# A change to a kernel

A Trainium2 kernel in raw Bass. Each change is traced through the code before it is run; then its result is given, and at the end why.

## The reference

~~~python
import numpy as np
import jax
import jax.numpy as jnp
def _softmax(x, axis=-1):
    return jax.nn.softmax(x, axis=axis)
def _gelu(x):
    return jax.nn.gelu(x, approximate=True)
def _silu(x):
    return jax.nn.silu(x)
def _sigmoid(x):
    return jax.nn.sigmoid(x)
def _layernorm(x, axis=-1, eps=1e-05):
    m = jnp.mean(x, axis=axis, keepdims=True)
    v = jnp.var(x, axis=axis, keepdims=True)
    return (x - m) / jnp.sqrt(v + eps)
def _scatter_add(tgt, idx, src, axis=0):
    return tgt.at[idx].add(src)
def _segment_sum(src, seg, n):
    return jax.ops.segment_sum(src, seg, n)
kernel_name = 'mk_adj_ffn_d1_adj_r2_af7ca8'
def setup_inputs(seed: int=0):
    np.random.seed(seed)
    _w = jnp.asarray
    def _rec_inputs():
        import jax
        import jax.numpy as jnp
        _gk = jax.random.key(seed)
        x = 7.22e-05 + 1 * jax.random.normal(jax.random.fold_in(_gk, 1), (16, 512, 128), jnp.float32)
        _w = (1.0 + jnp.arange(512, dtype=jnp.float32)) ** (-0.5)
        _w = _w / _w.mean()
        _pij = jnp.clip(0.00390625 * _w[:, None] * _w[None, :], 0.0, 1.0)
        _a = jax.random.uniform(jax.random.fold_in(_gk, 2), (16, 512, 512)) < _pij
        adj = _a.astype(jnp.int32)
        return (x, adj)
    x, adj = _rec_inputs()
    def _L0_gnn_setup():
        import jax, jax.numpy as jnp
        import numpy as np
        B, N, IN_F, OUT_F = (32, 512, 128, 128)
        ALPHA = 0.2
        NEG_INF = -9000000000000000.0
        key = jax.random.key(seed)
        k1, k2, k3, k4 = jax.random.split(key, 4)
        h = jax.random.normal(k1, (B, N, IN_F), dtype=jnp.float32)
        adj = jax.random.randint(k2, (B, N, N), 0, 2, dtype=jnp.int32)
        W = jax.random.normal(k3, (OUT_F, IN_F), dtype=jnp.float32) * 0.05
        a = jax.random.normal(k4, (1, 2 * OUT_F), dtype=jnp.float32) * 0.05
        return {'h': h, 'adj': adj, 'W': W, 'a': a}
    _L0_gnn_all = _L0_gnn_setup()
    _L0_gnn_in = {k: v for k, v in _L0_gnn_all.items() if k in ('W', 'a')}
    del _L0_gnn_all
    def _L0_ffn_setup():
        import math
        import jax, jax.numpy as jnp
        import numpy as np
        CAPACITY_FACTOR = 1.25
        TOP_K = 2
        LN_EPS = 1e-05
        def _layer_norm(x, gamma, beta):
            mu = jnp.mean(x, axis=-1, keepdims=True)
            var = jnp.var(x, axis=-1, keepdims=True)
            return (x - mu) * jax.lax.rsqrt(var + LN_EPS) * gamma + beta
        key = jax.random.key(seed)
        ks = jax.random.split(key, 4)
        B, S, D, F, E = (8, 2048, 128, 256, 8)
        x = jax.random.normal(ks[0], (B, S, D), dtype=jnp.float32)
        Wr = jax.random.normal(ks[1], (D, E), dtype=jnp.float32) / np.sqrt(D)
        br = jnp.zeros((E,), jnp.float32)
        W1 = jax.random.normal(ks[2], (E, D, F), dtype=jnp.float32) / np.sqrt(D)
        b1 = jnp.zeros((E, F), jnp.float32)
        W2 = jax.random.normal(ks[3], (E, F, D), dtype=jnp.float32) / np.sqrt(F)
        b2 = jnp.zeros((E, D), jnp.float32)
        gamma = jnp.ones((D,), jnp.float32)
        beta = jnp.zeros((D,), jnp.float32)
        return {'x': x, 'Wr': Wr, 'br': br, 'W1': W1, 'b1': b1, 'W2': W2, 'b2': b2, 'gamma': gamma, 'beta': beta}
    _L0_ffn_all = _L0_ffn_setup()
    _L0_ffn_in = {k: v for k, v in _L0_ffn_all.items() if k in ('Wr', 'br', 'W1', 'b1', 'W2', 'b2', 'gamma', 'beta')}
    del _L0_ffn_all
    return {'x': x, 'adj': adj, 'L0_gnn_W': _L0_gnn_in['W'], 'L0_gnn_a': _L0_gnn_in['a'], 'L0_ffn_Wr': _L0_ffn_in['Wr'], 'L0_ffn_br': _L0_ffn_in['br'], 'L0_ffn_W1': _L0_ffn_in['W1'], 'L0_ffn_b1': _L0_ffn_in['b1'], 'L0_ffn_W2': _L0_ffn_in['W2'], 'L0_ffn_b2': _L0_ffn_in['b2'], 'L0_ffn_gamma': _L0_ffn_in['gamma'], 'L0_ffn_beta': _L0_ffn_in['beta']}
def reference(x, adj, L0_gnn_W, L0_gnn_a, L0_ffn_Wr, L0_ffn_br, L0_ffn_W1, L0_ffn_b1, L0_ffn_W2, L0_ffn_b2, L0_ffn_gamma, L0_ffn_beta):
    import jax
    import jax.numpy as jnp
    def _L0_gnn_ref(h, adj, W, a):
        import jax, jax.numpy as jnp
        import numpy as np
        B, N, IN_F, OUT_F = (32, 512, 128, 128)
        ALPHA = 0.2
        NEG_INF = -9000000000000000.0
        Wh = jnp.einsum('bni,oi->bno', h, W)
        a1 = a[0, :OUT_F]
        a2 = a[0, OUT_F:]
        si = Wh @ a1
        sj = Wh @ a2
        e = jax.nn.leaky_relu(si[:, :, None] + sj[:, None, :], negative_slope=ALPHA)
        attention = jnp.where(adj > 0, e, NEG_INF)
        attention = jax.nn.softmax(attention, axis=-1)
        h_prime = jnp.einsum('bij,bjo->bio', attention, Wh)
        return jax.nn.elu(h_prime)
    def _L0_ffn_ref(x, Wr, br, W1, b1, W2, b2, gamma, beta):
        import math
        import jax, jax.numpy as jnp
        import numpy as np
        CAPACITY_FACTOR = 1.25
        TOP_K = 2
        LN_EPS = 1e-05
        def _layer_norm(x, gamma, beta):
            mu = jnp.mean(x, axis=-1, keepdims=True)
            var = jnp.var(x, axis=-1, keepdims=True)
            return (x - mu) * jax.lax.rsqrt(var + LN_EPS) * gamma + beta
        B, S, D = x.shape
        E = Wr.shape[1]
        N = B * S
        K = TOP_K
        logits = jnp.mean(x, axis=1) @ Wr + br
        routing_weights = jax.nn.softmax(logits, axis=-1)
        capacity = float(math.ceil(N * CAPACITY_FACTOR / E))
        expected_loads = routing_weights.sum(axis=0) * (N / B)
        scale = jnp.where(expected_loads > capacity, capacity / expected_loads, 1.0)
        routing_weights = jax.nn.softmax(routing_weights * scale, axis=-1)
        rw_tok = jnp.broadcast_to(routing_weights[:, None, :], (B, S, E)).reshape(N, E)
        top_w, top_i = jax.lax.top_k(rw_tok, K)
        top_w = jax.nn.softmax(top_w, axis=-1)
        xf = x.reshape(N, D)
        h = jax.nn.gelu(jnp.einsum('nd,edf->enf', xf, W1) + b1[:, None, :], approximate=False)
        y = jnp.einsum('enf,efd->end', h, W2) + b2[:, None, :]
        w_dense = jnp.zeros((N, E), x.dtype).at[jnp.arange(N)[:, None], top_i].add(top_w)
        out = jnp.einsum('ne,end->nd', w_dense, y).reshape(B, S, D)
        out = _layer_norm(out + x, gamma, beta)
        return out
    x = x + _L0_gnn_ref(_layernorm(x, axis=-1), adj, L0_gnn_W, L0_gnn_a)
    x = x + _L0_ffn_ref(_layernorm(x, axis=-1), L0_ffn_Wr, L0_ffn_br, L0_ffn_W1, L0_ffn_b1, L0_ffn_W2, L0_ffn_b2, L0_ffn_gamma, L0_ffn_beta)
    return x
_drawn_inputs = setup_inputs
def setup_inputs(seed=0):
    import zlib
    import numpy as np
    out = dict(_drawn_inputs(seed))
    spreads = {'L0_ffn_br': (0.0, 0.1),
     'L0_ffn_b1': (0.0, 0.381),
     'L0_ffn_b2': (0.0, 0.28),
     'L0_ffn_gamma': (1.0, 0.2),
     'L0_ffn_beta': (0.0, 0.1)}
    factors = {}
    for name, (base, spread) in spreads.items():
        noise = np.random.default_rng([zlib.crc32(name.encode()), seed]).standard_normal(out[name].shape)
        drawn = base * np.exp(spread * noise) if base else spread * noise
        out[name] = jnp.asarray(drawn.astype(out[name].dtype))
    for name, factor in factors.items():
        out[name] = (out[name] * factor).astype(out[name].dtype)
    return out
~~~

## The kernel

This version passes the check below. Parts that the changes do not touch are left out, as marked.

~~~python
from contextlib import ExitStack
import concourse.bass as bass
from concourse import mybir
F32 = mybir.dt.float32
F32R = mybir.dt.float32r
BF16 = mybir.dt.bfloat16
I32 = mybir.dt.int32
U32 = mybir.dt.uint32
ALU = mybir.AluOpType
ACT = mybir.ActivationFunctionType
AX_X = mybir.AxisListType.X
P = 128
# ... lines 13 to 16 left out
TOP_K = 2
def gat_moe_kernel(nc, x, adj, gnn_w, gnn_a, w_router, b_router, w1, b1, w2, b2, gamma, beta, out):
    B, N, D = x.shape
    E, _, F = w1.shape
    T = N // P
    FC = F // P
    KC = TOP_K * FC
# ... lines 24 to 30 left out
    with ExitStack() as ctx:
        def sb(name, shape, dt=F32):
            return ctx.enter_context(nc.sbuf_tensor(name, shape, dt))
        def psum(name, shape, dt=F32):
            return ctx.enter_context(nc.psum_tensor(name, shape, dt))
        def sem(name):
            return ctx.enter_context(nc.semaphore(name))
# ... lines 38 to 43 left out
        idle_in = sb("idle_in", [P, N], BF16)
# ... lines 45 to 82 left out
        wr_sb = sb("wr_sb", [P, E])
        br_sb = sb("br_sb", [B, E])
        b1_sb = sb("b1_sb", [E, F])
        b2_sb = sb("b2_sb", [E, D])
        expert_iota = sb("expert_iota", [B, E])
        r_logit = sb("r_logit", [B, E])
        r_scaled = sb("r_scaled", [B, E])
        r_exp = sb("r_exp", [B, E])
        r_weight = sb("r_weight", [B, E])
        r_scale = sb("r_scale", [B, E])
# ... lines 93 to 95 left out
        top_idx = sb("top_idx", [B, 8], U32)
        top_idxf = sb("top_idxf", [B, 8])
        top_w = sb("top_w", [B, 4])
        onehot = sb("onehot", [B, TOP_K, E])
        w_diag = sb("w_diag", [B, B, TOP_K])
        onehot_t = sb("onehot_t", [E, B, TOP_K])
        w_dense_t = sb("w_dense_t", [E, B])
        top_exp = sb("top_exp", [B, 2])
        r_neg = sb("r_neg", [B, 1])
        gate_bc = sb("gate_bc", [P, B * TOP_K])
# ... lines 106 to 112 stand in the diff
            def early(name, shape, dt=F32):
                return attention.enter_context(nc.sbuf_tensor(name, shape, dt))
# ... lines 115 to 117 left out
            h_exp = early("h_exp", [P, T * D])
            x1_part = early("x1_part", [P, T * D])
# ... lines 120 to 126 stand in the diff
                 for buf in (logit, prob_t) for q in range(T)]
        zs, zn, out_sb, zg = spare[0:2], spare[2:4], spare[4:6], spare[6]
# ... lines 129 to 132 left out
        lt_ps = [banks[:, 4, :], banks[:, 5, :]]
# ... lines 134 to 137 left out
        hid_ps = [banks[:, i, :] for i in range(4)]
# ... lines 139 to 177 left out
        s_x2t_ps = sem("x2_transposed")
        s_x2t = sem("x2t_ready")
        s_rps = sem("router_psum")
        s_rdve = sem("router_vector")
        s_ract = sem("router_scalar")
# ... lines 183 to 198 stand in the diff
        s_hid_ps = sem("hidden_in_psum")
        s_hid = sem("hidden_ready")
# ... lines 201 to 216 left out
        s_store = [sem("out_stored0"), sem("out_stored1")]
        router_steps = {}
# ... lines 219 to 226 stand in the diff
            def load_x(b):
                if b >= 4:
                    sp.wait_ge(s_x[b % 4], 16 * (b // 4))
                sp.dma_start(x_all[:, b, :].rearrange("p (t d) -> p t d", t=T), x_dram[b]).then_inc(s_x[b % 4], 16)
            def load_small():
                sp.dma_start(beta_less_one[:], beta.rearrange("(a d) -> a d", a=1).to_broadcast([P, D])).then_inc(s_gb, 16)
                sp.dma_start(gamma_bc[:], gamma.rearrange("(a d) -> a d", a=1).to_broadcast([P, D])).then_inc(s_gb, 16)
                sp.dma_start(wr_sb[:], w_router).then_inc(s_rw, 16)
                sp.dma_start(br_sb[:], b_router.rearrange("(a e) -> a e", a=1).to_broadcast([B, E])).then_inc(s_rw, 16)
                sp.dma_start(b1_sb[:], b1).then_inc(s_rw, 16)
                sp.dma_start(b2_sb[:], b2).then_inc(s_rw, 16)
            sp.dma_start(gnn_w_sb[:], gnn_w).then_inc(s_gw, 16)
            sp.dma_start(a_src[:], gnn_a[0:1, 0:D].rearrange("a d -> d a")).then_inc(s_gw, 16)
            sp.dma_start(a_dst[:], gnn_a[0:1, D:2 * D].rearrange("a d -> d a")).then_inc(s_gw, 16)
            load_x(0)
            load_x(1)
            sp.wait_ge(s_adj[0], 16)
            load_x(2)
            load_x(3)
            for b in range(4, B):
# ... lines 247 to 262 stand in the diff
                    sp.wait_ge(s_w2, TOP_K * (b - 1))
# ... lines 264 to 280 stand in the diff
                    sp.wait_ge(s_o, b + 1)
                    sp.dma_start(out_dram[b], out_sb[par].rearrange("p (t d) -> p t d", t=T)).then_inc(s_store[par], 16)
            sp.wait_ge(s_o, B - 1)
            sp.dma_start(out_dram[END], out_sb[0].rearrange("p (t d) -> p t d", t=T)).then_inc(s_store[0], 16)
            for t in range(T):
                sp.wait_ge(s_o_last, t + 1)
                sp.dma_start(out_dram[B - 1, :, t, :], out_sb[1][:, t * D:(t + 1) * D]).then_inc(s_out_last, 16)
            sp.wait_ge(s_out_last, 16 * T)
            sp.wait_ge(s_store[0], 16 * (B // 2))
            sp.wait_ge(s_store[1], 16 * (B // 2 - 1))
        @block.gpsimd
        def _(pool):
# ... lines 293 to 297 left out
            nc.gpsimd.iota(expert_iota[:], pattern=[[1, E]], base=0, channel_multiplier=0,
# ... lines 299 to 304 left out
            def norms(b):
                first, second = b < B, 0 <= b - NORM_LAG <= END
# ... lines 307 to 333 left out
            def scale_x2(b):
# ... lines 335 to 338 left out
                for t in range(T):
# ... lines 340 to 350 stand in the diff
                nc.gpsimd.tensor_scalar(veps2[:, pair], mv2[:, pair, 1], LN_EPS, 1.0, ALU.add, ALU.mult).then_inc(s_n2e, 1)
                pool.wait_ge(s_n2e, 1 + 2 * i)
                nc.gpsimd.tensor_tensor(rstd2[:, pair], veps2[:, pair], minus_half[:, pair], ALU.pow).then_inc(s_n2e, 1)
            def step(n):
                if 0 <= n + 3 <= END + NORM_LAG:
                    norms(n + 3)
                if 0 <= n - 2 <= END:
# ... lines 358 to 365 left out
            norms(2)
# ... lines 367 to 374 stand in the diff
            pool.wait_ge(s_gb, 32)
# ... lines 376 to 390 stand in the diff
                if b >= 1:
# ... lines 392 to 400 left out
                nc.gpsimd.tensor_tensor(nb3[par][:], nm3[:], rstd3[par][:], ALU.mult).then_inc(s_pch3, 1)
# ... lines 402 to 407 stand in the diff
            pool.wait_ge(s_pch3, 4 * (B - 1))
# ... lines 409 to 417 left out
        def _(dve):
            nc.vector.memset(idle_in[:], 1.0).then_inc(s_dconst, 1)
# ... lines 420 to 427 left out
            nc.vector.tensor_scalar(gnn_w_centred[:], gnn_w_sb[:], w_mean[:, 0:1], None, ALU.subtract).then_inc(s_centre, 1)
            def stats1(b):
                dve.wait_ge(s_x[b % 4], 16 * (b // 4) + 16)
                if b >= 2:
                    dve.wait_ge(s_norm, 2 * (b - 1))
                for t in range(0, T, 2):
                    nc.vector.bn_stats(bn12[b % 2][:, 0, t:t + 2, :].rearrange("p t k -> p (t k)"),
                                       x_all[:, b, t * D:(t + 2) * D].rearrange("p (t d) -> p d t", t=2)).then_inc(s_bn1, 1)
            def make_mask(b):
                dve.wait_ge(s_adj[b % 2], 16 * (b // 2) + 16)
                nc.vector.tensor_scalar(mask[:], adj_sb[b % 2][:], 0.0, -MASKED, ALU.is_le, ALU.mult).then_inc(s_mask, 1)
            def masked_max(b, t):
                if t == 0:
                    dve.wait_ge(s_mask, b + 1)
                    dve.wait_ge(s_dst, b + 1)
                nc.vector.tensor_tensor_reduce(out=masked_dst[b % 2][:, t, :], in0=mask[:, t, :], in1=dst_ps, scale=1.0,
                                               scalar=-3e38, op0=ALU.add, op1=ALU.max,
                                               accum_out=dst_max[:, t:t + 1]).then_inc(s_md, 1)
            def shift_max(b):
                dve.wait_ge(s_md, T * b + T)
                nc.vector.tensor_tensor(z_max[:], whx[b % 3][:, :, 1], dst_max[:], ALU.add).then_inc(s_shift, 1)
            def shift_row(b):
                dve.wait_ge(s_shift, 4 * b + 1)
                nc.vector.scalar_tensor_tensor(out=row_max[:], in0=z_max[:], scalar=ALPHA, in1=z_max[:], op0=ALU.mult,
                                               op1=ALU.max).then_inc(s_shift, 1)
            def shift_low(b):
                dve.wait_ge(s_shift, 4 * b + 2)
                if b >= 1:
                    dve.wait_ge(s_leaky, T * b)
                nc.vector.scalar_tensor_tensor(out=shift_neg[:], in0=whx[b % 3][:, :, 1], scalar=ALPHA, in1=row_max[:],
                                               op0=ALU.mult, op1=ALU.subtract).then_inc(s_shift, 1)
            def shift_high(b):
                dve.wait_ge(s_shift, 4 * b + 2)
                nc.vector.tensor_tensor(shift_pos[b % 2][:], whx[b % 3][:, :, 1], row_max[:], ALU.subtract).then_inc(s_shift, 1)
            def logits(b, t):
                if t == 0:
                    dve.wait_ge(s_shift, 4 * b + 4)
                dve.wait_ge(s_leaky, T * b + t + 1)
                if b >= 1:
                    dve.wait_ge(s_lt, T * (b - 1) + t + 1)
                nc.vector.scalar_tensor_tensor(out=logit[:, t, :], in0=masked_dst[b % 2][:, t, :],
                                               scalar=shift_pos[b % 2][:, t:t + 1], in1=leaky[:, t, :],
                                               op0=ALU.add, op1=ALU.max).then_inc(s_logit, 1)
            def invert_sums(b):
                if b >= 1:
                    dve.wait_ge(s_hatt, T * b)
                dve.wait_ge(s_av, T * b + T)
                nc.vector.reciprocal(inv_sum[:], av_ps[:, :, D]).then_inc(s_inv, 1)
            def residual_pos(b):
                dve.wait_ge(s_hatt, T * b + T)
                nc.vector.scalar_tensor_tensor(out=x1_part[:], in0=h_att[:].rearrange("p t d -> p (t d)"), scalar=0.0,
                                               in1=x_all[:, b, :], op0=ALU.max, op1=ALU.add).then_inc(s_x1p, 1)
# ... lines 480 to 491 left out
            def scale_x2_last(t):
                tile = slice(t * D, (t + 1) * D)
                dve.wait_ge(s_n2e, 2 + 2 * (t // 2))
                nc.vector.tensor_scalar(x_all[:, B - 1, tile], x1_all[:, B - 1, tile], mv2[:, t, 0:1], rstd2[:, t:t + 1],
                                        ALU.subtract, ALU.mult).then_inc(s_x2e, 1)
            def step(n):
# ... lines 498 to 513 left out
                if 0 <= n - 1 <= END:
                    invert_sums(n - 1)
                if 0 <= n + 1 <= B - 1:
                    masked_max(n + 1, 1)
                if 0 <= n <= B - 1:
                    logits(n, 2)
                if 0 <= n + 1 <= B - 1:
                    masked_max(n + 1, 2)
                if 0 <= n <= B - 1:
                    logits(n, 3)
                if 0 <= n + 1 <= B - 1:
                    masked_max(n + 1, 3)
                if 0 <= n - 1 <= END:
                    residual_pos(n - 1)
                if 0 <= n + 1 <= B - 1:
                    shift_max(n + 1)
                if 0 <= n + 2 <= B - 1:
                    make_mask(n + 2)
                if 0 <= n + 1 <= B - 1:
                    shift_row(n + 1)
            stats1(0)
            stats1(1)
            make_mask(0)
            for t in range(T):
                masked_max(0, t)
            shift_max(0)
# ... lines 540 to 551 stand in the diff
            masked_max(1, 2)
# ... lines 553 to 562 stand in the diff
                    dve.wait_ge(s_hid_ps, KC * (b - 1))
                dve.wait_ge(s_hi, b + 1)
                nc.vector.tensor_tensor(x2t_lo[par][:], x2t_all[:, b, :], x2t_hi[par][:].bitcast(F32),
                                        ALU.subtract).then_inc(s_x2lo, 1)
# ... lines 567 to 572 left out
            def residual_pos_tile(t):
                b, tile = B - 1, slice(t * D, (t + 1) * D)
# ... lines 575 to 577 left out
            def residual_neg_tile(t):
                b, tile = B - 1, slice(t * D, (t + 1) * D)
# ... lines 580 to 583 left out
            def stats_tile(t):
                b, tile = B - 1, slice(t * D, (t + 1) * D)
# ... lines 586 to 641 left out
            link(nc.vector.reciprocal(r_scale[:], r2_ps[0:B, 0:E]))
# ... lines 643 to 645 left out
            nc.vector.max_index(top_idx[:], top_val[:], r_scaled[:]).then_inc(s_idx, 1)
# ... lines 647 to 649 left out
            link(nc.vector.tensor_copy(top_idxf[:], top_idx[:]))
            for k in range(TOP_K):
# ... lines 652 to 656 left out
            link(nc.vector.tensor_scalar(top_w[:, 0:1], top_exp[:, 1:2], 1.0, r_s2[:, 3:4], ALU.subtract, ALU.mult))
            router_steps["difference"] = rc[0]
            dve.wait_ge(s_rps, 4)
            link(nc.vector.tensor_copy(onehot_t[:], r_ps[0:E, 0:TOP_K * B].rearrange("e (k b) -> e b k", k=TOP_K)))
# ... lines 661 to 664 left out
            link(nc.vector.tensor_tensor(top_w[:, 3:4], top_w[:, 2:3], top_w[:, 1:2], ALU.mult))
# ... lines 666 to 671 stand in the diff
            dve.wait_ge(s_rps, 6)
            link(nc.vector.tensor_copy(gate_bc[:], r_ps[:, 64:64 + B * TOP_K]))
            router_steps["spread"] = rc[0]
            link(nc.vector.tensor_tensor(onehot_t[:], onehot_t[:],
                                         gate_bc[0:E].rearrange("e (b k) -> e b k", k=TOP_K), ALU.mult))
            link(nc.vector.tensor_tensor(w_dense_t[:], onehot_t[:, :, 0], onehot_t[:, :, 1], ALU.add))
            router_steps["dense"] = rc[0]
            dve.wait_ge(s_rps, 7)
# ... lines 680 to 687 stand in the diff
            def add_beta(b):
# ... lines 689 to 713 left out
            def scale_gamma(b):
                par = b % 2
                dve.wait_ge(s_zn, T * b + T)
                if b >= 1:
                    dve.wait_ge(s_o, b)
                nc.vector.tensor_tensor(zg.rearrange("p (t d) -> p t d", t=T), zn[par].rearrange("p (t d) -> p t d", t=T),
                                        gamma_bc[:].unsqueeze(1).to_broadcast([P, T, D]), ALU.mult).then_inc(s_zg, 1)
            def finish(b):
                par = b % 2
                if b >= 2:
                    dve.wait_ge(s_store[par], 16 * (b // 2))
                dve.wait_ge(s_zg, b + 1)
                dve.wait_ge(s_x1b, b + 1)
                nc.vector.tensor_tensor(out_sb[par], zg, x1_all[:, b, :], ALU.add).then_inc(s_o, 1)
            dve.wait_ge(s_gb, 32)
            dve.wait_ge(s_x2, T * END)
# ... lines 730 to 737 stand in the diff
            add_b2(1)
            def step2(n):
# ... lines 740 to 745 left out
                if 0 <= n + 3 <= B - 1:
# ... lines 747 to 752 stand in the diff
                    scale_gamma(n - 1)
                if 0 <= n - 1 <= END - 1:
                    finish(n - 1)
            for n in range(B - 2):
                step2(n)
            def gamma_tile(t):
                par, tile = 1, slice(t * D, (t + 1) * D)
                nc.vector.scalar_tensor_tensor(out=zn[par][:, tile], in0=last_y_ps[t], scalar=mv3[par][:, t, 0:1],
                                               in1=gamma_bc[:], op0=ALU.subtract, op1=ALU.mult).then_inc(s_zg_last, 1)
            def out_tile(t):
                b, par, tile = B - 1, 1, slice(t * D, (t + 1) * D)
# ... lines 764 to 771 left out
            def last_stats(t):
                b, par = B - 1, (B - 1) % 2
                if t == 0:
                    dve.wait_ge(s_mv3, T * (B - 1))
                    dve.wait_ge(s_pch3, 4 * (b - 1))
                dve.wait_ge(s_y_last, t + 1)
# ... lines 778 to 791 stand in the diff
            gamma_tile(1)
            finish(END)
            last_stats(2)
# ... lines 795 to 797 left out
            last_stats(3)
# ... lines 799 to 804 left out
        def _(act):
            def copy_xnt(b):
                act.wait_ge(s_xt_ps, b + 1)
                if b >= 1:
                    act.wait_ge(s_wh_ps, b)
                nc.scalar.copy(xnt[:], tr_ps).then_inc(s_xt, 1)
            def copy_wh(b):
                act.wait_ge(s_wh_ps, b + 1)
                if b < 3:
                    act.wait_ge(s_dconst, 5)
                else:
                    act.wait_ge(s_av, T * (b - 2))
                    act.wait_ge(s_shift, 4 * (b - 2))
                act.wait_ge(s_norm, 2 * b + 2)
                for t in range(T):
                    nc.scalar.activation(whx[b % 3][:, t, 0:D + 2], wh_ps[:, t, 0:D + 2], ACT.Copy,
                                         scale=rstd12[b % 4][:, 0, t:t + 1]).then_inc(s_wh, 1)
            def leaky_part(b, t):
                if t == 0:
                    act.wait_ge(s_shift, 4 * b + 3)
                if b >= 1:
                    act.wait_ge(s_logit, T * (b - 1) + t + 1)
                nc.scalar.activation(leaky[:, t, :], masked_dst[b % 2][:, t, :], ACT.Identity,
                                     bias=shift_neg[:, t:t + 1], scale=ALPHA).then_inc(s_leaky, 1)
# ... lines 829 to 852 left out
            def probs(b, t):
                act.wait_ge(s_lt, T * b + t + 1)
                if b >= 1:
                    act.wait_ge(s_av, T * (b - 1) + t + 1)
                nc.scalar.activation(prob_t[:, t, :], lt_ps[t % 2], ACT.Exp).then_inc(s_prob, 1)
            def copy_x2t(b):
                act.wait_ge(s_x2t_ps, b + 1)
                nc.scalar.activation(x2t_all[:, b, :], tr_ps, ACT.Copy, accum_out=x2_sum[:, b:b + 1]).then_inc(s_x2t, 1)
            def scale_x2_before_last():
                b, c = END, END + NORM_LAG
                act.wait_ge(s_x1, b + 1)
                act.wait_ge(s_n2, 2 * b + 2)
                for t in range(T):
# ... lines 866 to 875 stand in the diff
                if 0 <= n <= B - 1:
                    probs(n, 1)
                if 0 <= n - 1 <= END:
                    exp_h(n - 1)
                if 0 <= n + 2 <= B - 1:
                    copy_wh(n + 2)
                if 0 <= n <= B - 1:
                    probs(n, 2)
                if 0 <= n <= B - 1:
                    probs(n, 3)
                if 0 <= n + 1 <= B - 1:
                    leaky_part(n + 1, 0)
                if 0 <= n + 1 <= B - 1:
                    leaky_part(n + 1, 1)
                if 0 <= n - 2 <= END:
                    copy_x2t(n - 2)
                if 0 <= n + 1 <= B - 1:
                    leaky_part(n + 1, 2)
                if 0 <= n + 1 <= B - 1:
                    leaky_part(n + 1, 3)
                if 0 <= n + 3 <= B - 1:
                    copy_xnt(n + 3)
                if 0 <= n + 1 <= B - 1:
                    probs(n + 1, 0)
            def split_hi(b):
                par = b % 2
                if b >= 2:
                    act.wait_ge(s_hid_ps, KC * (b - 1))
                nc.scalar.copy(x2t_hi[par][:], x2t_all[:, b, :]).then_inc(s_hi, 1)
            copy_xnt(0)
            act.wait_ge(s_prep_ps, 1)
            nc.scalar.copy(wh_weights[:], dst_ps[:, 0:D + 2]).then_inc(s_prep, 1)
            copy_wh(0)
            copy_xnt(1)
            copy_wh(1)
            for t in range(T):
# ... lines 912 to 921 stand in the diff
            probs(B - 1, 2)
# ... lines 923 to 931 stand in the diff
            split_hi(0)
# ... lines 933 to 935 left out
                                 accum_out=r_s1[:, 2:3]).then_inc(s_ract, 1)
# ... lines 937 to 945 stand in the diff
            nc.scalar.activation(top_exp[:], top_val[:, 0:TOP_K], ACT.Exp, bias=r_neg[:]).then_inc(s_ract, 1)
# ... lines 947 to 950 left out
            def norm_z(b):
# ... lines 952 to 955 left out
                for t in range(T):
                    tile = slice(t * D, (t + 1) * D)
                    nc.scalar.activation(zn[par][:, tile], zs[par][:, tile], ACT.Identity, bias=nb3[par][:, t:t + 1],
                                         scale=rstd3[par][:, t:t + 1]).then_inc(s_zn, 1)
            def apply_gelu(b):
                par = b % 2
                if b >= 2:
                    act.wait_ge(s_y, b - 1)
# ... lines 964 to 971 stand in the diff
                if b >= 2:
                    act.wait_ge(s_y, b - 1)
                for k in range(TOP_K):
                    nc.scalar.activation(w2s[par][:, k], w2r[par][:, k], ACT.Copy,
                                         scale=gate_bc[:, b * TOP_K + k:b * TOP_K + k + 1]).then_inc(s_w2, 1)
            act.wait_ge(s_rdve, router_steps["selected"])
            apply_gelu(0)
# ... lines 979 to 987 stand in the diff
                    scale_w2(n + 1)
                if 0 <= n - 1 <= END - 1:
# ... lines 990 to 1004 stand in the diff
                if b >= 1:
# ... lines 1006 to 1010 left out
            def project(b):
                pe.wait_ge(s_xt, b + 1)
                if b >= 1:
                    pe.wait_ge(s_wh, T * b)
                for t in range(T):
                    last = nc.tensor.matmul(wh_ps[:, t, 0:D + 2], xnt[:, t * P:(t + 1) * P], wh_weights[:],
                                            start=True, stop=True)
                last.then_inc(s_wh_ps, 1)
# ... lines 1019 to 1026 left out
            def transpose_x2(b):
                if b == B - 1:
                    pe.wait_ge(s_x2e, T)
                elif b == END:
# ... lines 1031 to 1038 left out
                last.then_inc(s_x2t_ps, 1)
# ... lines 1040 to 1086 left out
            keep_busy(8)
# ... lines 1088 to 1096 left out
            project(0)
            keep_busy(5)
            spread_dst(0)
            transpose_x(1)
            keep_busy(2)
            project(1)
# ... lines 1103 to 1112 stand in the diff
            attend(0, 1)
            spread_dst(2)
# ... lines 1115 to 1127 left out
            def stay_warm(times):
                for _ in range(times):
                    nc.tensor.matmul(lt_ps[0], mask[:, 0, 0:P], mask[:, 1, :], start=True, stop=True)
            transpose_x2(B - 3)
            stay_warm(WARM[0])
            transpose_x2(B - 2)
            stay_warm(WARM[1])
# ... lines 1135 to 1143 left out
            nc.tensor.matmul(r_ps[0:B, 0:E], x2_sum[:], wr_sb[:], start=True, stop=True).then_inc(s_rps, 1)
            transpose_x2(B - 1)
            stay_warm(WARM[2])
            pe.wait_ge(s_rdve, router_steps["weighted"])
            nc.tensor.matmul(r2_ps[0:B, 0:E], ones[0:B, 0:B], r_weight[:], start=True, stop=True).then_inc(s_rps, 1)
            stay_warm(WARM[3])
            pe.wait_ge(s_rdve, router_steps["onehot"])
            for k in range(TOP_K):
                last = nc.tensor.transpose(r_ps[0:E, 16 * k:16 * k + B], onehot[:, k, :], ident[0:B, 0:B])
            last.then_inc(s_rps, 1)
            def select_b1():
                pe.wait_ge(s_rdve, router_steps["transposed"])
                oh = onehot_t[:].rearrange("e b k -> e (b k)")
                for c in range(FC):
                    last = nc.tensor.matmul(r2_ps[:, 64 + c * B * TOP_K:64 + (c + 1) * B * TOP_K],
                                            b1_sb[:, c * P:(c + 1) * P], oh, start=True, stop=True)
                last.then_inc(s_rps, 1)
            def spread_gates():
                pe.wait_ge(s_rdve, router_steps["gated"])
                nc.tensor.matmul(r_ps[:, 64:64 + B * TOP_K], ones[0:B, :], w_diag[:].rearrange("b c k -> b (c k)"),
                                 start=True, stop=True).then_inc(s_rps, 1)
# ... lines 1165 to 1190 stand in the diff
                pe.wait_ge(s_w2, TOP_K * b + TOP_K)
                if b >= 2:
                    pe.wait_ge(s_z, b - 1)
                for t in range(T):
                    for kc in range(KC):
                        last = nc.tensor.matmul(y_ps[par][:, t * D:(t + 1) * D], hidden[par][:, kc, t * P:(t + 1) * P],
                                                w2s[par][:, kc // FC, kc % FC, :], start=(kc == 0), stop=(kc == KC - 1))
# ... lines 1198 to 1200 left out
            def last_out_part():
# ... lines 1202 to 1207 left out
                pe.wait_ge(s_hid, KC * b + 1)
                last_residual(3)
                pe.wait_ge(s_w2, TOP_K * b + TOP_K)
                pe.wait_ge(s_hid, KC * b + KC)
                for t in range(T):
                    for kc in range(KC):
                        last = nc.tensor.matmul(last_y_ps[t], hidden[par][:, kc, t * P:(t + 1) * P],
# ... lines 1215 to 1230 stand in the diff
_OUTS = [((16, 512, 128), 'float32')]
def kernel(**inputs):
# ... lines 1233 to 1242 left out
    for i, (shape, dtype) in enumerate(_OUTS):
# ... lines 1244 to 1248 left out
~~~

## The check

Each version is built for the chip and then run in the instruction-level simulator with its race detector on. The run must end, and the outputs must be finite and agree with the reference within bounds. A version can fail by a data race, a semaphore race, a deadlock, NaN or inf, wrong values, a read of memory that it has not written, or a refusal by the build. The simulator fills memory that was never written with NaN and refuses most reads of bytes that still belong to an earlier tile. The race detector takes semaphore waits and drains, with what follows from them, as order. Queue order serves between TensorE's matmuls and transposes, except in the row-tile case below; on another engine it does not order a compute instruction's write after an earlier compute instruction's read, whatever the distance. It also counts as data races, when nothing orders them, two engines on one PSUM bank and 32-partition quadrant, reads included; two matmuls from different row tiles of one tiling mode into one bank and quadrant; and two Pool instructions in which different Q7 cores both read or both write the same 16 partitions, the cores being counted from each operand's start partition. A wait on an engine's compute instruction covers its earlier compute instructions. Most reads of SBUF or PSUM bytes last written under another tensor's name are refused, padding included.

## Change 1, to the kernel above

~~~diff
--- before.py
+++ after.py
@@ -106,7 +106,8 @@
         b1_sel = sb("b1_sel", [P, FC, B * TOP_K])
         b2_rows = sb("b2_rows", [B, D])
         b2_spread = nc.dram_tensor("b2_spread", [B, D], F32, kind="Internal")
-        w1_parts = sb("w1_parts", [P, E, 2, F], F32R)
+        w1_all = sb("w1_all", [P, E, F])
+        w1_raw = [sb(f"w1_raw{i}", [P, TOP_K, F]) for i in range(3)]
         w2r = [sb(f"w2r{i}", [P, TOP_K, FC, D]) for i in range(2)]
         w2s = [sb(f"w2s{i}", [P, TOP_K, FC, D]) for i in range(2)]
         with ExitStack() as attention:
@@ -120,7 +121,7 @@
         b2_mix = sb("b2_mix", [P, B, D])
         x2t_hi = [sb(f"x2t_hi{i}", [P, N], F32R) for i in range(2)]
         x2t_lo = [sb(f"x2t_lo{i}", [P, N], F32R) for i in range(2)]
-        w1_pair = [sb(f"w1_pair{i}", [P, TOP_K, 2, F], F32R) for i in range(2)]
+        w1_pair = [sb(f"w1_pair{i}", [P, TOP_K, 2, F], F32R) for i in range(3)]
         masked_dst = [masked_even, masked_odd]
         hidden = [masked_even, leaky]
         spare = [buf[:].rearrange("p t (u n) -> p (t u) n", u=N // P)[:, q * T:(q + 1) * T, :].rearrange("p t d -> p (t d)")
@@ -183,16 +184,16 @@
         s_idx = sem("top_idx_ready")
         s_b2_row = sem("b2_rows_ready")
         s_b2_out = sem("b2_rows_spread")
-        s_b2mix = [sem("b2_mix_loaded0"), sem("b2_mix_loaded1")]
+        s_b2mix = [sem(f"b2_mix_loaded{i}") for i in range(3)]
         s_n2e = sem("norm2_end_chain")
-        s_pick = [sem("first_w1_copied0"), sem("first_w1_copied1")]
+        s_pick = sem("first_w1_copied")
         s_x1b = sem("x1b_ready")
         s_x2e = sem("x2_last_tiles")
         s_x2f = sem("x2_before_last_ready")
         s_w1raw = sem("w1_raw_loaded")
         s_w1hi = sem("w1_high_parts_ready")
         s_w1lo = sem("w1_low_parts_ready")
-        s_w1 = [sem("w1_loaded0"), sem("w1_loaded1")]
+        s_w1 = [sem(f"w1_loaded{i}") for i in range(3)]
         s_w2r = [sem("w2_loaded0"), sem("w2_loaded1")]
         s_hi = sem("x2t_high_part_ready")
         s_x2lo = sem("x2t_low_part_ready")
@@ -219,8 +220,8 @@
         END = B - 2
         NORM_LAG = 5
         PAIRS = T // 2
-        WARM = (6, 2, 2, 7)
-        B2_FIRST = 4
+        WARM = (11, 3, 2, 7)
+        B2_PARTS = (0, 2, 5, B)
         block = ctx.enter_context(nc.Block())
         @block.sync
         def _(sp):
@@ -247,16 +248,15 @@
                 sp.wait_ge(s_mask, b - 3)
                 load_x(b)
                 if b == 5:
-                    sp.dma_start(w1_parts[:, :, 1, :].bitcast(F32), w1.rearrange("e p f -> p e f")).then_inc(s_w1raw, 16)
+                    sp.dma_start(w1_all[:], w1.rearrange("e p f -> p e f")).then_inc(s_w1raw, 16)
                 if b == 7:
                     load_small()
             def load_w1(b):
-                par = b % 2
-                if b >= 2:
-                    sp.wait_ge(s_hid_ps, KC * (b - 1))
+                if b >= 3:
+                    sp.wait_ge(s_w1lo, b - 2)
                 for k in range(TOP_K):
                     e = sp.value_load(top_idx[b:b + 1, k:k + 1], min_val=0, max_val=E - 1)
-                    sp.dma_start(w1_pair[par][:, k].bitcast(F32), w1_parts[:, e].bitcast(F32)).then_inc(s_w1[par], 16)
+                    sp.dma_start(w1_raw[b % 3][:, k, :], w1[e]).then_inc(s_w1[b % 3], 16)
             def load_w2(b):
                 par = b % 2
                 if b >= 2:
@@ -264,17 +264,15 @@
                 for k in range(TOP_K):
                     e = sp.value_load(top_idx[b:b + 1, k:k + 1], min_val=0, max_val=E - 1)
                     sp.dma_start(w2r[par][:, k, :, :], w2[e].rearrange("(c p) d -> p c d", p=P)).then_inc(s_w2r[par], 16)
-            sp.wait_ge(s_w1lo, 4)
-            sp.wait_ge(s_x2t_ps, B)
             sp.wait_ge(s_idx, 1)
             load_w1(1)
             load_w2(0)
+            load_w1(2)
             load_w2(1)
-            load_w1(2)
-            load_w2(2)
             for n in range(B):
-                if 1 <= n < B - 2:
-                    load_w1(n + 2)
+                if n + 3 < B:
+                    load_w1(n + 3)
+                if n + 2 < B:
                     load_w2(n + 2)
                 if n >= 2:
                     b, par = n - 2, n % 2
@@ -340,11 +338,6 @@
                     tile = slice(t * D, (t + 1) * D)
                     nc.gpsimd.tensor_scalar(x_all[:, b, tile], x1_all[:, b, tile], rstd12[c % 4][:, 1, t:t + 1],
                                             nb2[c % 2][:, t:t + 1], ALU.mult, ALU.add).then_inc(s_x2, 1)
-            def split_w1_lo(part):
-                es = slice(part * E // 4, (part + 1) * E // 4)
-                pool.wait_ge(s_w1hi, part + 1)
-                nc.gpsimd.tensor_tensor(w1_parts[:, es, 1, :], w1_parts[:, es, 1, :].bitcast(F32),
-                                        w1_parts[:, es, 0, :].bitcast(F32), ALU.subtract).then_inc(s_w1lo, 1)
             def norm2_last_pair(i):
                 pair = slice(2 * i, 2 * i + 2)
                 pool.wait_ge(s_mv2, 2 * i + 2)
@@ -367,8 +360,6 @@
             load_adj(3)
             for n in range(B):
                 step(n)
-                if 5 <= n < 9:
-                    split_w1_lo(n - 5)
             norms(END + NORM_LAG)
             for i in range(PAIRS):
                 norm2_last_pair(i)
@@ -376,15 +367,19 @@
             nc.gpsimd.tensor_scalar(beta_less_one[:], beta_less_one[:], -1.0, 1.0, ALU.add, ALU.mult).then_inc(s_const, 1)
             pool.wait_ge(s_const, 4)
             pool.wait_ge(s_idx, 1)
-            e = pool.value_load(top_idx[0:1, 1:2], min_val=0, max_val=E - 1)
-            pool.wait_ge(s_w1lo, 4)
-            nc.gpsimd.tensor_copy(w1_pair[0][:, 1], w1_parts[:, e]).then_inc(s_pick[1], 1)
+            pool.wait_ge(s_w1raw, 16)
+            for k in range(TOP_K):
+                e = pool.value_load(top_idx[0:1, k:k + 1], min_val=0, max_val=E - 1)
+                nc.gpsimd.tensor_copy(w1_raw[0][:, k, :], w1_all[:, e]).then_inc(s_pick, 1)
             pool.wait_ge(s_b2_row, 1)
             nc.gpsimd.dma_start(b2_spread[:, :], b2_rows[:]).then_inc(s_b2_out, 16)
             pool.wait_ge(s_b2_out, 16)
-            for i, part in enumerate((slice(0, B2_FIRST), slice(B2_FIRST, B))):
+            def load_b2(i):
+                part = slice(B2_PARTS[i], B2_PARTS[i + 1])
                 nc.gpsimd.dma_start(b2_mix[:, part, :], b2_spread[part, :].rearrange("(a b) d -> a b d", a=1).to_broadcast(
                     [P, part.stop - part.start, D])).then_inc(s_b2mix[i], 16)
+            load_b2(0)
+            load_b2(1)
             def norm3(b):
                 par = b % 2
                 base = 4 * b
@@ -402,6 +397,8 @@
             def step2(n):
                 if 0 <= n <= B - 1:
                     norm3(n)
+                if n == 0:
+                    load_b2(2)
             for n in range(B - 1):
                 step2(n)
             b, par = B - 1, (B - 1) % 2
@@ -540,12 +537,10 @@
             shift_row(0)
             shift_low(0)
             shift_high(0)
+            stats1(2)
             make_mask(1)
-            stats1(2)
-            stats1(3)
-            stats1(4)
+            logits(0, 0)
             masked_max(1, 0)
-            logits(0, 0)
             logits(0, 1)
             masked_max(1, 1)
             logits(0, 2)
@@ -553,10 +548,36 @@
             logits(0, 3)
             masked_max(1, 3)
             shift_max(1)
+            stats1(3)
+            shift_row(1)
+            shift_low(1)
+            shift_high(1)
             make_mask(2)
-            shift_row(1)
-            for n in range(1, B):
+            stats1(4)
+            stats1(5)
+            masked_max(2, 0)
+            logits(1, 0)
+            logits(1, 1)
+            invert_sums(0)
+            masked_max(2, 1)
+            logits(1, 2)
+            masked_max(2, 2)
+            logits(1, 3)
+            masked_max(2, 3)
+            residual_pos(0)
+            shift_max(2)
+            make_mask(3)
+            shift_row(2)
+            for n in range(2, B):
                 step(n)
+            def split_w1_lo(b):
+                if b == 0:
+                    dve.wait_ge(s_pick, TOP_K)
+                if b >= 3:
+                    dve.wait_ge(s_hid_ps, KC * (b - 2))
+                dve.wait_ge(s_w1hi, b + TOP_K)
+                nc.vector.tensor_tensor(w1_pair[b % 3][:, :, 1, :], w1_raw[b % 3][:],
+                                        w1_pair[b % 3][:, :, 0, :].bitcast(F32), ALU.subtract).then_inc(s_w1lo, 1)
             def split_x2t_lo(b):
                 par = b % 2
                 if b >= 2:
@@ -666,6 +687,7 @@
             for k in range(TOP_K):
                 link(nc.vector.tensor_scalar(w_diag[:, :, k], ident[0:B, 0:B], top_w[:, 2 + k:3 + k], None, ALU.mult))
             router_steps["gated"] = rc[0]
+            split_w1_lo(0)
             dve.wait_ge(s_rps, 5)
             link(nc.vector.tensor_copy(b1_sel[:], r2_ps[:, 64:64 + FC * B * TOP_K].rearrange("p (c n) -> p c n", c=FC)))
             router_steps["selected"] = rc[0]
@@ -680,8 +702,8 @@
             nc.vector.tensor_copy(b2_rows[:], r2_ps[0:B, 128:128 + D]).then_inc(s_b2_row, 1)
             def add_b2(b):
                 par = b % 2
-                if b == B2_FIRST:
-                    dve.wait_ge(s_b2mix[1], 16)
+                if b in B2_PARTS[1:3]:
+                    dve.wait_ge(s_b2mix[B2_PARTS.index(b)], 16)
                 nc.vector.tensor_tensor(x_all[:, b, :].rearrange("p (t d) -> p t d", t=T),
                                         x_all[:, b, :].rearrange("p (t d) -> p t d", t=T),
                                         b2_mix[:, b, :].unsqueeze(1).to_broadcast([P, T, D]), ALU.add).then_inc(s_x2b, 1)
@@ -730,8 +752,10 @@
             dve.wait_ge(s_x2f, T)
             dve.wait_ge(s_const, 4)
             add_beta(0)
+            split_w1_lo(1)
             add_beta(1)
             split_x2t_lo(2)
+            split_w1_lo(2)
             dve.wait_ge(s_b2mix[0], 16)
             dve.wait_ge(s_x2t_ps, B)
             add_b2(0)
@@ -747,6 +771,8 @@
                     split_x2t_lo(n + 3)
                 if 0 <= n <= B - 1:
                     aggregate3(n)
+                if 0 <= n + 3 <= B - 1:
+                    split_w1_lo(n + 3)
                 if 0 <= n + 2 <= B - 1:
                     add_b2(n + 2)
                 if 0 <= n - 1 <= END - 1:
@@ -778,14 +804,14 @@
                 nc.vector.bn_stats(bn3[:, t, :], last_y_ps[t]).then_inc(s_bn3_last, 1)
                 dve.wait_ge(s_bn3_last, t + 1)
                 nc.vector.bn_aggr(mv3[par][:, t, :], bn3[:, t, :]).then_inc(s_mv3_last, 1)
+            scale_gamma(END - 1)
+            finish(END - 1)
             sum_z(END)
             stats3(END)
             aggregate3(END)
-            scale_gamma(END - 1)
-            finish(END - 1)
             last_stats(0)
+            last_stats(1)
             scale_gamma(END)
-            last_stats(1)
             dve.wait_ge(s_zg, END)
             dve.wait_ge(s_mv3_last, 2)
             gamma_tile(0)
@@ -866,10 +892,6 @@
                     tile = slice(t * D, (t + 1) * D)
                     nc.scalar.activation(x_all[:, b, tile], x1_all[:, b, tile], ACT.Identity, bias=nb2[c % 2][:, t:t + 1],
                                          scale=rstd12[c % 4][:, 1, t:t + 1]).then_inc(s_x2f, 1)
-            def split_w1_hi(part):
-                es = slice(part * E // 4, (part + 1) * E // 4)
-                act.wait_ge(s_w1raw, 16)
-                nc.scalar.copy(w1_parts[:, es, 0, :], w1_parts[:, es, 1, :].bitcast(F32)).then_inc(s_w1hi, 1)
             def step(n):
                 if 0 <= n - 1 <= END:
                     normalize(n - 1)
@@ -912,10 +934,16 @@
                 leaky_part(0, t)
             copy_xnt(2)
             probs(0, 0)
-            for n in range(B - 1):
+            copy_wh(2)
+            probs(0, 1)
+            probs(0, 2)
+            probs(0, 3)
+            for t in range(T):
+                leaky_part(1, t)
+            copy_xnt(3)
+            probs(1, 0)
+            for n in range(1, B - 1):
                 step(n)
-                if 4 <= n < 8:
-                    split_w1_hi(n - 4)
             normalize(B - 2)
             probs(B - 1, 1)
             exp_h(B - 2)
@@ -923,9 +951,9 @@
             probs(B - 1, 3)
             last_normalize(0)
             last_normalize(1)
-            copy_x2t(B - 3)
             last_normalize(2)
             last_normalize(3)
+            copy_x2t(B - 3)
             scale_x2_before_last()
             copy_x2t(B - 2)
             act.wait_ge(s_logit, T * B)
@@ -937,9 +965,10 @@
             act.wait_ge(s_x2t_ps, B)
             nc.scalar.copy(x2t_all[:, B - 1, :], tr_ps).then_inc(s_x2t, 1)
             act.wait_ge(s_idx, 1)
-            e = act.value_load(top_idx[0:1, 0:1], min_val=0, max_val=E - 1)
-            act.wait_ge(s_w1lo, 4)
-            nc.scalar.copy(w1_pair[0][:, 0], w1_parts[:, e]).then_inc(s_pick[0], 1)
+            act.wait_ge(s_w1raw, 16)
+            for k in range(TOP_K):
+                e = act.value_load(top_idx[0:1, k:k + 1], min_val=0, max_val=E - 1)
+                nc.scalar.copy(w1_pair[0][:, k, 0, :], w1_all[:, e]).then_inc(s_w1hi, 1)
             act.wait_ge(s_rdve, router_steps["rescaled"])
             nc.scalar.activation(r_exp[:], r_scaled[:], ACT.Exp, bias=r_neg[:],
                                  accum_out=r_s2[:, 2:3]).then_inc(s_ract, 1)
@@ -964,8 +993,15 @@
                 for kc in range(KC):
                     k, c = kc // FC, kc % FC
                     act.wait_ge(s_hid_ps, KC * b + kc + 1)
+                    if b == 0 and kc == KC - 1:
+                        split_w1_hi(1)
                     nc.scalar.activation(hidden[par][:, kc, :], hid_ps[kc], ACT.Gelu,
                                          bias=b1_sel[:, c, b * TOP_K + k:b * TOP_K + k + 1]).then_inc(s_hid, 1)
+            def split_w1_hi(b):
+                act.wait_ge(s_w1[b % 3], 32 * (b // 3) + (32 if b % 3 else 0))
+                if b >= 3:
+                    act.wait_ge(s_hid_ps, KC * (b - 2))
+                nc.scalar.copy(w1_pair[b % 3][:, :, 0, :], w1_raw[b % 3][:]).then_inc(s_w1hi, 1)
             def scale_w2(b):
                 par = b % 2
                 act.wait_ge(s_w2r[par], 32 * (b // 2) + 32)
@@ -979,9 +1015,12 @@
             split_hi(2)
             act.wait_ge(s_rdve, router_steps["spread"])
             scale_w2(0)
+            split_w1_hi(2)
             def step2(n):
                 if 0 <= n + 1 <= B - 1:
                     apply_gelu(n + 1)
+                if 0 <= n + 3 <= B - 1:
+                    split_w1_hi(n + 3)
                 if 0 <= n + 3 <= B - 1:
                     split_hi(n + 3)
                 if 0 <= n + 1 <= B - 1:
@@ -990,15 +1029,15 @@
                     norm_z(n - 1)
             for n in range(B - 2):
                 step2(n)
+            apply_gelu(B - 1)
             scale_w2(B - 1)
             norm_z(END - 1)
-            apply_gelu(B - 1)
             norm_z(END)
         @block.tensor
         def _(pe):
-            def keep_busy(times):
+            def keep_busy(times, unread=lt_ps[0]):
                 for _ in range(times):
-                    nc.tensor.matmul(lt_ps[0], idle_in[:, 0:P], idle_in[:], start=True, stop=True)
+                    nc.tensor.matmul(unread, idle_in[:, 0:P], idle_in[:], start=True, stop=True)
             def transpose_x(b):
                 if b >= 5:
                     pe.wait_ge(s_x2t, b - 4)
@@ -1103,10 +1142,11 @@
             keep_busy(5)
             spread_dst(1)
             transpose_x(2)
-            keep_busy(8)
+            keep_busy(5)
             transpose_logits(0, 0)
+            keep_busy(3, lt_ps[1])
+            project(2)
             transpose_logits(0, 1)
-            project(2)
             transpose_logits(0, 2)
             attend(0, 0)
             transpose_logits(0, 3)
@@ -1165,26 +1205,36 @@
             def mix_b2():
                 pe.wait_ge(s_rdve, router_steps["dense"])
                 nc.tensor.matmul(r2_ps[0:B, 128:128 + D], w_dense_t[:], b2_sb[:], start=True, stop=True).then_inc(s_rps, 1)
-            def hidden_part(b, between=(None,) * KC):
-                par = b % 2
-                first = b == 0
-                if not first:
-                    pe.wait_ge(s_w1[par], 32 * (b // 2) + 32 * par)
+            def early_hidden_part(b, between=(None,) * KC):
                 pe.wait_ge(s_x2lo, b + 1)
                 for kc in range(KC):
-                    k, c = kc // FC, kc % FC
-                    if first and c == 0:
-                        pe.wait_ge(s_pick[k], 1)
+                    k, columns = kc // FC, slice(kc % FC * P, (kc % FC + 1) * P)
+                    pe.wait_ge(s_w1hi, k + 1 if b == 0 else b + TOP_K)
                     if b >= 1:
                         pe.wait_ge(s_hid, KC * (b - 1) + kc + 1)
+                    hi = w1_pair[b][:, k, 0, columns]
+                    nc.tensor.matmul(hid_ps[kc], hi, x2t_hi[b][:], start=True, stop=False)
+                    nc.tensor.matmul(hid_ps[kc], hi, x2t_lo[b][:], start=False, stop=False)
+                    if between[kc] is not None:
+                        between[kc]()
+                pe.wait_ge(s_w1lo, b + 1)
+                for kc in range(KC):
+                    k, columns = kc // FC, slice(kc % FC * P, (kc % FC + 1) * P)
+                    nc.tensor.matmul(hid_ps[kc], w1_pair[b][:, k, 1, columns], x2t_hi[b][:], start=False,
+                                     stop=True).then_inc(s_hid_ps, 1)
+            def hidden_part(b):
+                par = b % 2
+                pe.wait_ge(s_x2lo, b + 1)
+                pe.wait_ge(s_w1lo, b + 1)
+                for kc in range(KC):
+                    k, c = kc // FC, kc % FC
+                    pe.wait_ge(s_hid, KC * (b - 1) + kc + 1)
                     columns = slice(c * P, (c + 1) * P)
-                    hi, lo = w1_pair[par][:, k, 0, columns], w1_pair[par][:, k, 1, columns]
+                    hi, lo = w1_pair[b % 3][:, k, 0, columns], w1_pair[b % 3][:, k, 1, columns]
                     nc.tensor.matmul(hid_ps[kc], lo, x2t_hi[par][:], start=True, stop=False)
                     nc.tensor.matmul(hid_ps[kc], hi, x2t_lo[par][:], start=False, stop=False)
                     nc.tensor.matmul(hid_ps[kc], hi, x2t_hi[par][:], start=False,
                                      stop=True).then_inc(s_hid_ps, 1)
-                    if between[kc] is not None:
-                        between[kc]()
             def out_part(b):
                 par = b % 2
                 pe.wait_ge(s_hid, KC * b + KC)
@@ -1215,16 +1265,18 @@
                                                 w2s[par][:, kc // FC, kc % FC, :], start=False, stop=(kc == KC - 1))
                     last.then_inc(s_y_last, 1)
             pe.wait_ge(s_x2t, B)
-            hidden_part(0, (select_b1, spread_gates, mix_b2, None))
+            early_hidden_part(0, (select_b1, spread_gates, mix_b2, None))
             def step2(n):
-                if 0 <= n + 1 <= B - 1:
+                if n == 0:
+                    early_hidden_part(1)
+                else:
                     hidden_part(n + 1)
                 if 0 <= n <= B - 1:
                     out_part(n)
             for n in range(B - 2):
                 step2(n)
+            hidden_part(B - 1)
             out_part(B - 2)
-            hidden_part(B - 1)
             last_out_part()
 _INS = ['x', 'adj', 'L0_gnn_W', 'L0_gnn_a', 'L0_ffn_Wr', 'L0_ffn_br', 'L0_ffn_W1', 'L0_ffn_b1', 'L0_ffn_W2', 'L0_ffn_b2',
         'L0_ffn_gamma', 'L0_ffn_beta']
~~~

### Trace

1. Hunks in order.
   - SBUF: `w1_parts` (16384 B a partition) becomes `w1_all` (8192) plus three `w1_raw` (6144). `w1_pair` goes from 2 to 3 slots of 4096 B.
   - Semaphores: `s_b2mix` x3, one `s_pick`, `s_w1` x3. Constants: `WARM`, `B2_PARTS = (0, 2, 5, B)`.
   - SP: one load into `w1_all`. `load_w1` fetches `w1[e]` into `w1_raw[b % 3]`, and the start waits and load order change.
   - Pool: `split_w1_lo` leaves. Two copies fill `w1_raw[0]`, and `b2_mix` loads in three parts.
   - DVE: steps 0 and 1 are written out. `split_w1_lo(b)` arrives, `add_b2` waits per part, and the tail is reordered.
   - ACT: the start is written out, `split_w1_hi(b)` arrives, `copy_x2t(B - 3)` and `apply_gelu(B - 1)` move.
   - PE: `keep_busy` may target `lt_ps[1]`, `project(2)` moves up, `early_hidden_part` arrives, and `hidden_part(B - 1)` precedes `out_part(B - 2)`.

2. Space. The permanent part shrinks by 2048 B and the late region grows by 4096 B, so growth is at most 2048 B. The other allocations and early buffers are partly left out, so the total cannot be formed.

3. Does the third `w1_pair` land on live attention buffers? `w1_pair` shares space with `early` tensors. Its first writers are ACT after `act.wait_ge(s_idx, 1)` and DVE in the router. `s_idx` follows all DVE attention work. The preceding `act.wait_ge(s_x2t_ps, B)` covers PE up to `transpose_x2(B - 1)`. SP no longer writes this region, so losing `s_x2t_ps` there exposes nothing: `w1_raw` is allocated outside `attention`.

4. First reads by name. `w1_all` is filled by DMA, and Pool and ACT both wait `s_w1raw` 16. `w1_raw[0]` is filled by Pool for k = 0 and 1, and DVE waits `s_pick` 2. `w1_pair[0][:, k, 0]` is written by ACT. `w1_all[:, e]` is [P, F], matching both destinations. F32 inputs with F32R outputs are SBUF work, legal on these engines.

5. Do the `s_w1` counts fit? Slot 0 receives b = 3, 6, 9..., 32 each; b = 0 is not loaded. The formula `32 * (b // 3) + (32 if b % 3 else 0)` gives b=1: 32, b=2: 32, b=3: 32, b=4: 64, b=6: 64, b=15: 160. Slot 0 after b=15 has five loads, 160. Could load 4 help meet the wait for 32 on slot 1? It needs `s_w1lo` 2, hence `s_w1hi` 3, hence ACT past that wait. Full counts are awaited, as the Trainium skill's DMA page requires.

6. `s_w1hi`: two increments for b = 0, then hi(1) makes 3, hi(2) 4, hi(15) 17. `dve.wait_ge(s_w1hi, b + TOP_K)` asks 2, 3, 4, 17. PE's early waits ask 1 and 2, then 3 for b = 1. All agree.

7. Reuse of `w1_raw`: load 3 waits `s_w1lo` 1, load 15 waits 13, which is lo(12). lo(b) itself waited for hi(b), so both readers are done. Reuse of `w1_pair`: hi(3) and lo(3) wait `s_hid_ps` 4, hi(15) waits 52, the end of hidden(12). The early form increments only on its last matmul per bank, after `pe.wait_ge(s_w1lo, b + 1)`, so the DVE read of hi is covered too.

8. Does the router start deadlock? PE does kc 0, `select_b1`, kc 1, `spread_gates` (needs "gated"), kc 2, `mix_b2` (needs "dense"), kc 3, then waits `s_w1lo` 1. DVE reaches "gated", does lo(0) with `s_pick` 2 and `s_w1hi` 2, then takes `s_rps` 5, 6, 7. ACT's hi copies stand before its router exponentials. Pool's copies precede its `s_b2_row` wait. Each need is met earlier.

9. Batch 1: PE waits `s_w1hi` 3. ACT produces it inside `apply_gelu(0)` at kc 3 after `s_hid_ps` 4, which lo(0) allows. DVE lo(1) waits that same 3, then `split_x2t_lo(2)` waits hid 4 and `s_hi` 3, then lo(2) waits `s_w1hi` 4, given after `scale_w2(0)`. SP issues loads 1 and 2 with no wait beyond `s_idx`. Nothing circles.

10. Middle trip n = 3. SP load 6 follows `load_w2(4)` (`s_w2` 6, ACT step 1) and store 0 (`s_o` 1, DVE step 1), with `s_w1lo` 4 from DVE step 0. ACT needs it in step 3 and DVE after it. PE `hidden_part(4)` wants `s_w1lo` 5, from DVE step 1. This leaves slack of a step or more.

11. Open groups in `hid_ps`: four banks 0 to 3, each with one open group. The zero region is one bank, so starts do not disturb one another. The between-matmuls go to `r_ps` and `r2_ps`, whose banks are left out. The earlier code let ACT read `hid_ps[0]` beside those writes and let kc 3 run right after `mix_b2` before DVE's copy, so a shared bank would already collide. For b = 1 each start waits `s_hid` kc + 1.

12. `b2_mix`: parts 0:2, 2:5, 5:16. `add_b2(0)` waits part 0, `add_b2(2)` index 1, `add_b2(5)` index 2. `load_b2(2)` follows norm3(0) on Pool, which needs aggregate3(0) only. Closed.

13. DVE start. `stats1(5)` needs `s_norm` 8, that is norms(3) in Pool step(0), fed by `stats1(3)` and following `load_adj(3)`. make_mask(1) and make_mask(2) both precede it. load_x(5) waits `s_mask` 2, met. `make_mask(2)` overwrites `mask` after `shift_max(1)` waited `s_md` 8. `masked_max(2, 0)` rewrites `masked_dst[0]`: it waits `s_dst` 3, and `spread_dst(2)` follows `transpose_logits(0, 3)` on PE, past logits(0, 3). `shift_low(1)` waits `s_leaky` 4. The written-out step 1 follows the printed order of `step`; lines 498 to 513 are unseen.

14. ACT and PE start. PE gives `project(2)` before `transpose_logits(0, 1)`, and ACT does `copy_wh(2)` before `probs(0, 1)`; the orders match. project(2) needs copy_xnt(2), before probs(0, 0). Does the filler collide? probs(0, 0) reads bank 4 while the three fillers write `lt_ps[1]`, bank 5, whose first reader is probs(0, 1), behind the transpose's semaphore.

15. Attention tail. `copy_x2t(B - 3)` now follows last_normalize(3). PE transposes x2(B - 3) before x2(B - 2), and the printed DVE and PE lines make no last tile depend on that copy. Part of this tail is unseen.

16. Final tail. PE: hidden(15) needs `s_hid` 60 and `s_w1lo` 16, both from loop steps. ACT: gelu(15) waits `s_y` 14, from out_part(13), then `scale_w2(15)`, norm_z(13). DVE: `scale_gamma(13)` waits norm_z(13) before sum_z(14). Even if `last_out_part` waits for sum_z(14), gelu(15) needs only hidden(15), already issued, so there is no cycle. `last_stats(1)` before `scale_gamma(14)` needs `s_y_last` 2, independent of it. `gamma_tile` waits `s_zg` 14, which is scale_gamma(13), the last reader of `zn[1]`.

17. Weighing: every count and reuse agrees. The riskiest new access is ACT rewriting `w1_pair[b % 3]`, closed by `act.wait_ge(s_hid_ps, KC * (b - 2))`. What remains is the unformed space total and the unseen tail lines. The forecast is a pass.

Verdict before the run: it passes the check (chance of passing: 85 in 100).

### Result

The version passed the check. It also gave the right result on a Trainium2 chip.

## Why change 1 passed

A near version produced NaN or inf:

~~~text
NonfiniteError: dt.float32@banks_set+2048:[[4096, 128], [1, 512]]_acted has 65536 nonfinite elements, 100%
~~~

From that version to this one:

~~~diff
--- before.py
+++ after.py
@@ -1036,7 +1036,7 @@
         @block.tensor
         def _(pe):
-            def keep_busy(times):
+            def keep_busy(times, unread=lt_ps[0]):
                 for _ in range(times):
-                    nc.tensor.matmul(lt_ps[0], idle_in[:, 0:P], idle_in[:], start=True, stop=True)
+                    nc.tensor.matmul(unread, idle_in[:, 0:P], idle_in[:], start=True, stop=True)
             def transpose_x(b):
                 if b >= 5:
@@ -1145,5 +1145,5 @@
             keep_busy(5)
             transpose_logits(0, 0)
-            keep_busy(3)
+            keep_busy(3, lt_ps[1])
             project(2)
             transpose_logits(0, 1)
~~~

The easiest place to break is PE's warm-up filler in batch 0. `lt_ps` is `[banks[:, 4, :], banks[:, 5, :]]`, and `probs(0, 0)` reads `lt_ps[0]` once `s_lt` reaches 1. In the near version `keep_busy(3)` followed `transpose_logits(0, 0)` and wrote `lt_ps[0]` with `start=True`, replacing the transposed logits. `idle_in` is all 1.0, so each element became a sum of 128 ones, 128, and `ACT.Exp` of 128 exceeds fp32.

The message fits. The view has 4096 elements a row, eight banks of 512, so +2048 is bank 4. 65536 is 128 × 512, the whole tile, and "acted" points to an activation; `probs(0, 0)` is the likely reader. Nothing orders the filler against that read either, but the message reports the values.

`keep_busy(3, lt_ps[1])` moves the filler to bank 5, which holds nothing yet. `transpose_logits(0, 1)` overwrites it later on the same TensorE queue, and ACT reads bank 5 only after that transpose's increment. The earlier `keep_busy(5)` may use `lt_ps[0]` because it precedes the transpose. The original kernel's `keep_busy(8)` stood before `transpose_logits(0, 0)` for the same reason. The rule comes from the code; TensorE write order is the Trainium skill's PSUM page.

The `w1_pair` rotation also holds, through `act.wait_ge(s_hid_ps, KC * (b - 2))` and `pe.wait_ge(s_w1lo, b + 1)`.

The trace in hindsight. The forecast was right. Step 14 decided the place where the near version broke: filler in bank 5 while `probs(0, 0)` reads bank 4. It did not work out that filler in bank 4 would make the exponential infinite.

Step 8 is false in "ACT's hi copies stand before its router exponentials": the activation with `accum_out=r_s1[:, 2:3]` stands before those copies, most likely an exponential; the later ones into `r_exp` and `top_exp` come after. The deadlock argument survives.

Step 11 leaned on the earlier code and on unseen banks for `r_ps` and `r2_ps`. Steps 13 and 15 leaned on left-out lines. The result settles these, and the space total left open in step 2, for this version.

To carry over. When dummy warm-up matmuls are moved or split around real ones, check that their PSUM target holds no result still to be read, and that the next real writer of that bank comes later on the TensorE queue.
